# A change to a kernel

A Trainium2 kernel in Tile for eight cores. Each change is traced through the code before it is run; then its result is given, and at the end why.

## The inputs

The reference program's inputs, by name, type and shape, before any split over the cores:

~~~text
L0_attn_x: bfloat16 [16, 256, 256]
L0_attn_W_q: bfloat16 [256, 256]
L0_attn_W_kv: bfloat16 [256, 256]
L0_attn_W_o: bfloat16 [256, 256]
L0_ffn_select_weight: bfloat16 [8, 256, 8]
L0_ffn_select_mean_diff: bfloat16 [8, 256]
L0_ffn_imp_center: bfloat16 [8]
L0_ffn_imp_slope: bfloat16 [8]
L0_ffn_lora_update: bfloat16 [8, 256, 8]
L0_ffn_lora_degen: bfloat16 [8, 256, 8]
L0_ffn_bias_w: bfloat16 [8, 256]
L0_ffn_debias_w: bfloat16 [8, 256]
L1_attn_W_qkv: bfloat16 [768, 256]
L1_attn_W_o: bfloat16 [256, 256]
L1_ffn_W_fc: bfloat16 [1024, 256]
L1_ffn_W_proj: bfloat16 [256, 1024]
~~~

## The kernel

This version passes the check below. Lines that stand in the diff are not repeated here, as marked.

~~~python
import numpy as np
import ml_dtypes
import concourse.bass as bass
import concourse.tile as tile
from concourse import mybir
from concourse.kernels.custom_comms.mesh import tile_mesh_allgather_device
FP = mybir.dt.float32
BF = mybir.dt.bfloat16
ACT = mybir.ActivationFunctionType
ALU = mybir.AluOpType
AX = mybir.AxisListType
ALL = [list(range(8))]
def input_shard_spec():
    every = ("core_a", "core_b", "hbm")
    return {
        "L0_attn_x": (every, None, None),
        "L1_ffn_W_fc": (every, None),
        "L1_ffn_W_proj": (None, every),
    }
def _constants():
    m = np.arange(16)
    re = np.zeros((8, 16))
    im = np.zeros((8, 16))
    re[0] = 0.25
    im[0] = 0.25 * (-1.0) ** m
    for k in range(1, 8):
        re[k] = np.sqrt(2.0) / 4 * np.cos(2 * np.pi * k * m / 16)
        im[k] = np.sqrt(2.0) / 4 * np.sin(2 * np.pi * k * m / 16)
    dft = np.zeros((128, 2, 8, 8))
    for h in range(8):
        dft[h * 16:h * 16 + 16, 0, h, :] = re.T
        dft[h * 16:h * 16 + 16, 1, h, :] = im.T
    inv = np.zeros((3, 8, 16))
    inv[0, 0] = 1.0
    inv[1, 0] = (-1.0) ** m
    for k in range(1, 8):
        inv[0, k] = np.cos(2 * np.pi * k * m / 16)
        inv[1, k] = -np.cos(2 * np.pi * k * m / 16)
        inv[2, k] = np.sin(2 * np.pi * k * m / 16)
    inv /= 16.0
    back = np.zeros((128, 3, 8, 8))
    for h in range(8):
        for x in range(3):
            back[h * 16:h * 16 + 16, x, h, :] = inv[x].T
    ones_h = np.zeros((128, 128))
    for h in range(16):
        ones_h[h * 8:h * 8 + 8, h * 8:h * 8 + 8] = 1.0
    tri = np.concatenate([np.triu(np.ones((128, 128))), np.ones((128, 128))], axis=1)
    sel = np.zeros((128, 8, 32))
    for c in range(8):
        for d in range(16):
            sel[c * 16 + d, c, d] = 1.0
    first = np.concatenate([np.eye(128), dft.reshape(128, 128)], axis=1)
    rest = np.concatenate([ones_h, tri, back.reshape(128, 192), sel.reshape(128, 256)], axis=1)
    diag = np.zeros((8, 136))
    for n in range(8):
        diag[n, n * 8:n * 8 + 8] = -1.0
        diag[n, 64 + n] = -0.5
        diag[n, 72 + n * 8:72 + n * 8 + 8] = -1.0
    bf = lambda a: np.ascontiguousarray(a).astype(ml_dtypes.bfloat16)
    return bf(first), bf(rest), diag.astype(np.float32)
def kernel(tc: tile.TileContext, ins: dict, outs: list) -> None:
    nc = tc.nc
    out = outs[0]
    np_first, np_rest, np_diag = _constants()
    first_d = nc.inline_tensor(np_first)
    rest_d = nc.inline_tensor(np_rest)
    diag_d = nc.inline_tensor(np_diag)
    nc.scalar.preload_act_table_set("natural_log_exp_and_others")
    import contextlib
    with contextlib.ExitStack() as es:
# ... lines 72 to 83 stand in the diff
        xv = ins["L0_attn_x"].rearrange("b (t p) d -> p (b t) d", p=128)
        nc.sync.dma_start(out=xt[:, 0:2, :], in_=xv[:, 0:2, :])
        wq = cst.tile([128, 2, 256], BF, name="wq")
        nc.scalar.dma_start(out=wq[:], in_=ins["L0_attn_W_q"].rearrange("(r p) d -> p r d", p=128))
        wkv = cst.tile([128, 2, 256], BF, name="wkv")
        nc.scalar.dma_start(out=wkv[:], in_=ins["L0_attn_W_kv"].rearrange("(r p) d -> p r d", p=128))
        nc.sync.dma_start(out=xt[:, 2:4, :], in_=xv[:, 2:4, :])
        rest = cst.tile([128, 128 + 256 + 192 + 256], BF, name="rest")
        nc.sync.dma_start(out=rest[:], in_=rest_d[:, :])
        wo = cst.tile([128, 2, 256], BF, name="wo")
        nc.scalar.dma_start(out=wo[:], in_=ins["L0_attn_W_o"].rearrange("(r p) d -> p r d", p=128))
        wsl = cst.tile([128, 8, 64], BF, name="wsl")
        nc.sync.dma_start(out=wsl[:, 0:4, :], in_=ins["L1_ffn_W_fc"].rearrange("p (g c) -> p g c", c=64))
        for dc in range(2):
            nc.sync.dma_start(
                out=wsl[:, 4 + 2 * dc:6 + 2 * dc, :],
                in_=ins["L1_ffn_W_proj"][dc * 128:dc * 128 + 128, :].rearrange("p (g c) -> p g c", c=64),
            )
        wraw = cst.tile([128, 3, 8, 16], BF, name="wraw")
        for i, nm in enumerate(["L0_ffn_select_weight", "L0_ffn_lora_update", "L0_ffn_lora_degen"]):
            nc.gpsimd.dma_start(out=wraw[:, i, :, :], in_=ins[nm].rearrange("n (p j) s -> p n (j s)", j=2))
        md = cst.tile([16, 256], BF, name="md")
        nc.gpsimd.dma_start(out=md[0:8, :], in_=ins["L0_ffn_select_mean_diff"][:, :])
        nc.gpsimd.dma_start(out=md[8:16, :], in_=ins["L0_ffn_debias_w"][:, :])
        zw = cst.tile([72, 256], BF, name="zw")
        nc.gpsimd.dma_start(out=zw[64:72, :], in_=ins["L0_ffn_bias_w"][:, :])
        cen = cst.tile([128, 2, 8], BF, name="cen")
        nc.gpsimd.dma_start(out=cen[:, 0, :], in_=ins["L0_ffn_imp_center"][:].unsqueeze(0).to_broadcast([128, 8]))
        nc.gpsimd.dma_start(out=cen[:, 1, :], in_=ins["L0_ffn_imp_slope"][:].unsqueeze(0).to_broadcast([128, 8]))
        diag = cst.tile([8, 136], FP, name="diag")
        nc.gpsimd.dma_start(out=diag[:], in_=diag_d[:, :])
        wqkv = cst.tile([128, 6, 256], BF, name="wqkv")
        nc.sync.dma_start(out=wqkv[:], in_=ins["L1_attn_W_qkv"].rearrange("(r p) d -> p r d", p=128))
        wo1 = cst.tile([128, 2, 256], BF, name="wo1")
        nc.sync.dma_start(out=wo1[:], in_=ins["L1_attn_W_o"].rearrange("(r p) d -> p r d", p=128))
        ident = first[:, 0:128]
        dft = first[:, 128:256]
        ones_h = rest[:, 0:128]
        tri = rest[:, 128:384]
        back = rest[:, 384:576].rearrange("p (x c) -> p x c", x=3)
        sel = rest[:, 576:832].rearrange("p (c m) -> p c m", c=8)
        eps5 = cst.tile([128, 1], FP, name="eps5")
        nc.vector.memset(eps5[:], 1e-5)
        eps7 = cst.tile([128, 1], FP, name="eps7")
# ... lines 128 to 135 stand in the diff
        vt = []
        for b in range(2):
            v = cst.tile([128, 4, 2, 4, 32], BF, name=f"vt{b}")
# ... lines 139 to 160 stand in the diff
                        p[:, (kc * 2 + t) * 128:(kc * 2 + t) * 128 + 128],
                        xt[:, 2 * b + t, kc * 128:kc * 128 + 128], ident,
                    )
            x_b = cst.tile([128, 2, 256], BF, name=f"xT{b}")
# ... lines 165 to 247 stand in the diff
        def ln_stats(z, name):
            st = wk.tile([128, 2, 6], FP, name="st" + name)
            mv = wk.tile([128, 2, 2], FP, name="mv" + name)
            rs = wk.tile([128, 2], FP, name="rs" + name)
            for t in range(2):
                nc.vector.bn_stats(out=st[:, t, :], in_=z[t])
                nc.vector.bn_aggr(out=mv[:, t, :], in_=st[:, t, :])
            rsqrt(rs[:], mv[:, :, 1], eps5[:])
            return mv, rs
        def ln_apply(dst, z, mv, rs):
            for t in range(2):
                nc.vector.tensor_scalar(
# ... lines 260 to 275 stand in the diff
                        kv[:, t * 256:t * 256 + 256], lhsT=xT[b][:, kc, t * 128:t * 128 + 128],
# ... lines 277 to 286 stand in the diff
                    start=(part == 0), stop=(part == 1),
                )
            rk = wk.tile([128, 2, 16], FP, name="rk")
            nc.vector.tensor_reduce(
                out=rk[:], in_=ksq[:].rearrange("p (t a h k) -> p t h a k", t=2, a=2, h=16), axis=AX.XY, op=ALU.add
            )
            rsqrt(rk[:], rk[:], None)
            rq = wk.tile([128, 256], FP, name="rq")
            rsqrt(rq[:], qn2[:, 0:256], None)
            kn = wk.tile([128, 2, 2, 128], BF, name="kn")
            for t in range(2):
                nc.vector.tensor_tensor(
                    out=kn[:, t, :, :].rearrange("p a (h k) -> p a h k", h=16),
                    in0=kv[:, t * 256:t * 256 + 256].rearrange("p (a h k) -> p a h k", a=2, h=16),
                    in1=rk[:, t, :].unsqueeze(1).unsqueeze(3).to_broadcast([128, 2, 16, 8]), op=ALU.mult,
# ... lines 302 to 311 stand in the diff
                nc.tensor.matmul(o[:, 128:256], lhsT=kn[:, 1, part, :], rhs=tri[:, 0:128], start=False, stop=True)
            cs = wk.tile([128, 2, 256], BF, name="cs")
            nc.scalar.copy(out=cs[:], in_=cum[:].rearrange("p (a c) -> p a c", a=2))
            pr = wk.tile([128, 4, 256], BF, name="pr")
# ... lines 316 to 322 stand in the diff
                    nc.tensor.matmul(
                        o, lhsT=pr[:, i, t * 128:t * 128 + 128], rhs=wox[:, x, :], start=(i == 0), stop=False
                    )
                for kc in range(2):
                    nc.tensor.matmul(
                        o[:, kc * 128:kc * 128 + 128], lhsT=xT[b][:, kc, t * 128:t * 128 + 128], rhs=ident,
                        start=False, stop=(kc == 1),
                    )
            zt = [z[:, t * 256:t * 256 + 256] for t in range(2)]
# ... lines 332 to 343 stand in the diff
                        p[:, (j * 2 + t) * 128:(j * 2 + t) * 128 + 128],
                        x_b[:, t, bass.ds(j, 128, step=2)], ident,
# ... lines 346 to 352 stand in the diff
                    nc.tensor.matmul(o, lhsT=x1T[:, j * 2 + t, :], rhs=wf[:, j, :], start=(j == 0), stop=False)
                nc.tensor.matmul(o, lhsT=one8[:], rhs=mc[:], start=False, stop=True)
            fv = f[:, 0:272].rearrange("p (t c) -> p t c", t=2)
            fsq = wk.tile([128, 2, 64], FP, name="fsq")
            nc.scalar.activation(out=fsq[:], in_=fv[:, :, 0:64], func=ACT.Square)
            r2 = wk.tile([128, 2], FP, name="r2")
            nc.vector.tensor_tensor(out=r2[:], in0=rs[:], in1=rs[:], op=ALU.mult)
            nx2 = wk.tile([128, 2], FP, name="nx2")
            nc.vector.scalar_tensor_tensor(
                out=nx2[:], in0=mv[:, :, 1], scalar=256.0, in1=r2[:], op0=ALU.mult, op1=ALU.mult
            )
            ga = wk.tile([128, 2, 8], FP, name="ga")
            nc.vector.scalar_tensor_tensor(
# ... lines 366 to 414 stand in the diff
                nc.vector.scalar_tensor_tensor(
                    out=y[:, t, :], in0=x_b[:, t, :], scalar=om[:, t:t + 1], in1=z[:, t * 256:t * 256 + 256],
                    op0=ALU.mult, op1=ALU.add,
                )
            yt = [y[:, t, :] for t in range(2)]
# ... lines 420 to 426 stand in the diff
                        p[:, (kc * 2 + t) * 128:(kc * 2 + t) * 128 + 128], x2[:, t, kc * 128:kc * 128 + 128], ident
# ... lines 428 to 439 stand in the diff
                        l0 = -((g - 256 * i) // 3)
                        l1 = -((g - 256 * (i + 1)) // 3)
                        n = l1 - l0
                        u0 = 3 * l0 + g - 256 * i
                        for kc in range(2):
                            nc.tensor.matmul(
                                mv_[:, m, bass.ds(u0, n, step=3)],
                                lhsT=wqkvT[:, kc, g * 256 + m * 128:g * 256 + m * 128 + 128],
                                rhs=x2T[b][:, kc, l0:l1], start=(kc == 0), stop=(kc == 1),
# ... lines 449 to 455 stand in the diff
                            sp[32 * j:32 * j + 32, c, :], lhsT=sel[:, c % 8, :],
                            rhs=ms[:, c // 8, 64 * j:64 * j + 64], start=True, stop=True,
                            tile_position=(0, 32 * j),
# ... lines 459 to 468 stand in the diff
                    nc.tensor.transpose(p[:, o:o + 128], vs[:, hh * 256 + kc * 128:hh * 256 + kc * 128 + 128], ident)
            v = vt[b]
            nc.vector.tensor_copy(
# ... lines 472 to 478 stand in the diff
                    s = pb.tile([128, 2, 2, 256], FP, tag="s", name="s")
                    for jj in range(2):
                        j = jp * 2 + jj
                        for kc in range(2):
                            nc.tensor.matmul(
                                s[:, jj, kc, :],
                                lhsT=ks[32 * j:32 * j + 16, hh * 256 + kc * 128:hh * 256 + kc * 128 + 128],
                                rhs=qs[32 * j:32 * j + 16, hh * 256:hh * 256 + 256], start=True, stop=True,
                                tile_position=(32 * j, 0),
                            )
                    pe = wk4.tile([128, 2, 2, 256], BF, name="pe")
                    nc.scalar.activation(out=pe[:], in_=s[:], func=ACT.Exp, scale=0.25)
                    for jj in range(2):
                        j = jp * 2 + jj
                        h = j * 4 + hh
                        for qc in range(2):
                            for kc in range(2):
                                nc.tensor.matmul(
                                    ov[qc][:, h, :], lhsT=pe[:, jj, kc, qc * 128:qc * 128 + 128],
                                    rhs=v[:, hh, kc, j, 0:17], start=(kc == 0), stop=(kc == 1),
                                )
            at = wk.tile([128, 2, 256], BF, name="at")
            for qc in range(2):
                rc = wk.tile([128, 16], FP, name="rc")
                nc.vector.reciprocal(out=rc[:], in_=ov[qc][:, :, 16])
                nc.vector.tensor_tensor(
# ... lines 505 to 511 stand in the diff
                        p[:, (kc * 2 + t) * 128:(kc * 2 + t) * 128 + 128], at[:, t, kc * 128:kc * 128 + 128], ident
# ... lines 513 to 519 stand in the diff
                    nc.tensor.matmul(
                        o, lhsT=aT[:, kc, t * 128:t * 128 + 128], rhs=wo1T[:, kc, :], start=(kc == 0), stop=False
                    )
                for kc in range(2):
                    nc.tensor.matmul(
                        o[:, kc * 128:kc * 128 + 128], lhsT=x2T[b][:, kc, t * 128:t * 128 + 128], rhs=ident,
                        start=False, stop=(kc == 1),
                    )
            zt = [z[:, t * 256:t * 256 + 256] for t in range(2)]
# ... lines 529 to 538 stand in the diff
                        p[:, (kc * 2 + t) * 128:(kc * 2 + t) * 128 + 128], x_b[:, t, kc * 128:kc * 128 + 128], ident
                    )
            x3T = wk.tile([128, 2, 256], BF, name="x3T")
# ... lines 542 to 550 stand in the diff
                            hp[:, rr * 256:rr * 256 + 256], lhsT=wall[:, rp * 2 + rr, kc * 128:kc * 128 + 128],
                            rhs=x3T[:, kc, :], start=(kc == 0), stop=(kc == 1),
                        )
                s_ = slice(rp * 2, rp * 2 + 2)
                nc.scalar.activation(
# ... lines 556 to 577 stand in the diff
                nc.vector.scalar_tensor_tensor(
                    out=y[:, t, :], in0=z[:, t * 256:t * 256 + 256], scalar=rm[:, t:t + 1], in1=x_b[:, t, :],
                    op0=ALU.mult, op1=ALU.add,
                )
            yt = [y[:, t, :] for t in range(2)]
            mv, rs = ln_stats(yt, "4")
            ob = wk.tile([128, 2, 256], BF, name="ob")
            ln_apply([ob[:, t, :] for t in range(2)], yt, mv, rs)
            oall = cst.tile([128, 8, 512], BF, name=f"oall{b}")
            tile_mesh_allgather_device(
                tc, oall[:], ob[:].rearrange("p t d -> p (t d)"), "R p f -> S p R f", replica_groups=ALL
            )
            ovw = out.rearrange("(r b) (t p) d -> b t p r d", b=2, p=128)
            for t in range(2):
# ... lines 592 to 594 stand in the diff
~~~

## The check

Each version is built for the chip and then run in the instruction-level simulator with its race detector on. The run must end, and the outputs must be finite and agree with the reference within bounds. A version can fail by a data race, a semaphore race, a deadlock, NaN or inf, wrong values, a read of memory that it has not written, or a refusal by the build. The simulator fills memory that was never written with NaN and refuses most reads of bytes that still belong to an earlier tile. Tile gives a tile its slot at its first write; tiles of one tag take their slots in the order in which the code first writes them, while other ready work may be reordered; a deadlock over slots is found when the kernel is built. The race detector takes semaphore waits and drains, with what follows from them, as order. Queue order serves between TensorE's matmuls and transposes, except in the row-tile case below; on another engine it does not order a compute instruction's write after an earlier compute instruction's read, whatever the distance. It also counts as data races, when nothing orders them, two engines on one PSUM bank and 32-partition quadrant, reads included; two matmuls from different row tiles of one tiling mode into one bank and quadrant; and two Pool instructions in which different Q7 cores both read or both write the same 16 partitions, the cores being counted from each operand's start partition. A wait on an engine's compute instruction covers its earlier compute instructions. Most reads of SBUF or PSUM bytes last written under another tensor's name are refused, padding included.

## Change 1, to the kernel above

~~~diff
--- before.py
+++ after.py
@@ -72,12 +72,16 @@
         cst = es.enter_context(tc.sbuf_pool(name="cst", bufs=1))
         wk = es.enter_context(tc.sbuf_pool(name="wk", bufs=2))
         wk4 = es.enter_context(tc.sbuf_pool(name="wk4", bufs=4))
-        ps = es.enter_context(tc.psum_pool(name="ps", bufs=4))
+        pg = [es.enter_context(tc.psum_pool(name=f"pg{i}", bufs=2)) for i in range(2)]
         pb = es.enter_context(tc.psum_pool(name="pb", bufs=2))
-        def bank(name):
-            return ps.tile([128, 512], FP, tag="b", name=name)
-        def bank16(name):
-            return ps.tile([128, 1024], BF, tag="b", name=name)
+        def bank(b, name):
+            return pg[b].tile([128, 512], FP, tag="b", name=name)
+        def bank16(b, name):
+            return pg[b].tile([128, 1024], BF, tag="b", name=name)
+        def wide(name):
+            return pb.tile([128, 1024], FP, tag="s", name=name)
+        def wide16(name):
+            return pb.tile([128, 2048], BF, tag="s", name=name)
         first = cst.tile([128, 256], BF, name="first")
         nc.scalar.dma_start(out=first[:], in_=first_d[:, :])
         xt = cst.tile([128, 4, 256], BF, name="xt")
@@ -128,8 +132,6 @@
         nc.vector.memset(eps7[:], float(np.finfo(np.float32).eps))
         one8 = cst.tile([8, 128], BF, name="one8")
         nc.vector.memset(one8[:], 1.0)
-        one1 = cst.tile([128, 1], BF, name="one1")
-        nc.vector.memset(one1[:], 1.0)
         tie = cst.tile([128, 8], FP, name="tie")
         for n in range(8):
             nc.vector.memset(tie[:, n:n + 1], float(8 - n))
@@ -139,22 +141,22 @@
             nc.gpsimd.memset(v[:], 1.0)
             vt.append(v)
         wqk = cst.tile([128, 2, 2, 256], BF, name="wqk")
+        p = wide("pw")
+        pv = p[:].rearrange("p (i kc part c) -> p i kc part c", i=2, kc=2, part=2)
         for i, w in enumerate([wq, wkv]):
-            p = bank("pw")
-            pv = p[:].rearrange("p (kc part c) -> p kc part c", kc=2, part=2)
             for kc in range(2):
                 for r in range(2):
                     nc.tensor.matmul(
-                        pv[:, kc, :, r * 64:r * 64 + 64], lhsT=w[:, r, kc * 128:kc * 128 + 128],
+                        pv[:, i, kc, :, r * 64:r * 64 + 64], lhsT=w[:, r, kc * 128:kc * 128 + 128],
                         rhs=dft.rearrange("p (a c) -> p a c", a=2), start=True, stop=True,
                     )
             if i == 0:
-                nc.vector.tensor_copy(out=wqk[:, i, :, :], in_=p[:].rearrange("p (a c) -> p a c", a=2))
+                nc.vector.tensor_copy(out=wqk[:, i, :, :], in_=p[:, 0:512].rearrange("p (a c) -> p a c", a=2))
             else:
-                nc.scalar.copy(out=wqk[:, i, :, :], in_=p[:].rearrange("p (a c) -> p a c", a=2))
+                nc.scalar.copy(out=wqk[:, i, :, :], in_=p[:, 512:1024].rearrange("p (a c) -> p a c", a=2))
         xT = []
         for b in range(2):
-            p = bank16("pxT")
+            p = bank16(b, "pxT")
             for kc in range(2):
                 for t in range(2):
                     nc.tensor.transpose(
@@ -165,83 +167,104 @@
             nc.vector.tensor_copy(out=x_b[:], in_=p[:, 0:512].rearrange("p (a c) -> p a c", a=2))
             xT.append(x_b)
         woT = cst.tile([128, 2, 256], BF, name="woT")
-        p = bank16("pwo")
-        for r in range(2):
-            for o in range(2):
-                nc.tensor.transpose(
-                    p[:, r * 256 + o * 128:r * 256 + o * 128 + 128], wo[:, o, r * 128:r * 128 + 128], ident
-                )
-        nc.scalar.copy(out=woT[:], in_=p[:, 0:512].rearrange("p (a c) -> p a c", a=2))
         wox = cst.tile([128, 3, 256], BF, name="wox")
-        for x in range(3):
-            p = bank("pwx")
+        def weights_wo():
+            p = wide16("pwo")
             for r in range(2):
+                for o in range(2):
+                    nc.tensor.transpose(
+                        p[:, r * 256 + o * 128:r * 256 + o * 128 + 128], wo[:, o, r * 128:r * 128 + 128], ident
+                    )
+            nc.vector.tensor_copy(out=woT[:], in_=p[:, 0:512].rearrange("p (a c) -> p a c", a=2))
+            p = wide("pwx")
+            for x in range(3):
+                for r in range(2):
+                    nc.tensor.matmul(
+                        p[r * 64:r * 64 + 64, x * 256:x * 256 + 256], lhsT=back[:, x, :], rhs=woT[:, r, :],
+                        start=True, stop=True,
+                    )
+            nc.scalar.copy(out=wox[:], in_=p[:, 0:768].rearrange("p (x c) -> p x c", x=3))
+        mdT = cst.tile([128, 2, 16], BF, name="mdT")
+        wf = cst.tile([128, 2, 136], BF, name="wf")
+        dg = cst.tile([128, 2, 64], BF, name="dg")
+        mc = cst.tile([8, 136], BF, name="mc")
+        slc = cst.tile([128, 2, 8], FP, name="slc")
+        def weights_ffn0():
+            wr = wraw[:].rearrange("p w n (j s) -> p w n j s", j=2)
+            p = wide16("pmd")
+            for j in range(2):
+                nc.tensor.transpose(p[:, j * 16:j * 16 + 16], md[:, bass.ds(j, 128, step=2)], ident[0:16, 0:16])
+            nc.vector.tensor_copy(out=mdT[:], in_=p[:, 0:32].rearrange("p (j n) -> p j n", j=2))
+            for j in range(2):
+                nc.gpsimd.tensor_copy(out=wf[:, j, 0:64].rearrange("p (n s) -> p n s", n=8), in_=wr[:, 0, :, j, :])
+                nc.gpsimd.tensor_copy(out=wf[:, j, 64:72], in_=mdT[:, j, 0:8])
+                nc.gpsimd.tensor_copy(out=wf[:, j, 72:136].rearrange("p (n s) -> p n s", n=8), in_=wr[:, 1, :, j, :])
+                nc.gpsimd.tensor_copy(out=dg[:, j, :].rearrange("p (n s) -> p n s", n=8), in_=wr[:, 2, :, j, :])
+            nc.gpsimd.tensor_copy(out=slc[:, 0, :], in_=cen[:, 1, :])
+            nc.gpsimd.tensor_tensor(out=slc[:, 1, :], in0=cen[:, 0, :], in1=cen[:, 1, :], op=ALU.mult)
+            p = wide("pmc")
+            for j in range(2):
+                nc.tensor.matmul(p[0:8, 0:72], lhsT=mdT[:, j, 0:8], rhs=wf[:, j, 0:72], start=(j == 0), stop=(j == 1))
+            for j in range(2):
                 nc.tensor.matmul(
-                    p[r * 64:r * 64 + 64, 0:256], lhsT=back[:, x, :], rhs=woT[:, r, :], start=True, stop=True
-                )
-            nc.scalar.copy(out=wox[:, x, :], in_=p[:, 0:256])
-        sab = wk.tile([128, 8], FP, name="sab")
-        nc.vector.tensor_reduce(out=sab[:], in_=wsl[:], axis=AX.X, op=ALU.add, apply_absolute_value=True)
-        scl = wk.tile([128, 8], BF, name="scl")
-        nc.vector.tensor_scalar(out=scl[:], in0=sab[:], scalar1=1.0 / 64, scalar2=1e-8, op0=ALU.mult, op1=ALU.max)
-        thr = wk.tile([128, 2, 8], FP, name="thr")
-        nc.vector.tensor_scalar(out=thr[:, 0, :], in0=scl[:], scalar1=257.0 / 512, scalar2=None, op0=ALU.mult)
-        nc.vector.tensor_scalar(out=thr[:, 1, :], in0=scl[:], scalar1=-257.0 / 512, scalar2=None, op0=ALU.mult)
-        gt = wk.tile([128, 8, 64], BF, name="gt")
-        lt = wk.tile([128, 8, 64], BF, name="lt")
-        b864 = [128, 8, 64]
-        nc.vector.tensor_tensor(out=gt[:], in0=wsl[:], in1=thr[:, 0, :].unsqueeze(2).to_broadcast(b864), op=ALU.is_gt)
-        nc.vector.tensor_tensor(out=lt[:], in0=wsl[:], in1=thr[:, 1, :].unsqueeze(2).to_broadcast(b864), op=ALU.is_lt)
-        nc.gpsimd.tensor_tensor(out=gt[:], in0=gt[:], in1=lt[:], op=ALU.subtract)
-        nc.gpsimd.tensor_tensor(out=gt[:], in0=gt[:], in1=scl[:].unsqueeze(2).to_broadcast(b864), op=ALU.mult)
-        p = bank16("ptw")
-        gf = gt[:].rearrange("p g c -> p (g c)")
-        for i in range(4):
-            nc.tensor.transpose(p[:, i * 128:i * 128 + 128], gf[:, i * 128:i * 128 + 128], ident)
-        mine = cst.tile([128, 512], BF, name="mine")
-        nc.scalar.copy(out=mine[:], in_=p[:, 0:512])
+                    p[0:8, 72:136], lhsT=mdT[:, j, 8:16], rhs=wf[:, j, 72:136], start=(j == 0), stop=(j == 1)
+                )
+            nc.vector.tensor_tensor(out=mc[:], in0=p[0:8, 0:136], in1=diag[:], op=ALU.mult)
+            p = wide16("pdg")
+            for j in range(2):
+                nc.tensor.transpose(p[0:64, j * 128:j * 128 + 128], dg[:, j, :], ident)
+            nc.vector.tensor_copy(
+                out=zw[0:64, :].rearrange("q (p j) -> q j p", j=2),
+                in_=p[0:64, 0:256].rearrange("q (j p) -> q j p", j=2),
+            )
+        wqkvT = cst.tile([128, 2, 768], BF, name="wqkvT")
+        wo1T = cst.tile([128, 2, 256], BF, name="wo1T")
         wall = cst.tile([128, 8, 512], BF, name="wall")
-        tile_mesh_allgather_device(tc, wall[:], mine[:], "R p f -> S p R f", replica_groups=ALL)
-        p = bank16("pmd")
-        for j in range(2):
-            nc.tensor.transpose(p[:, j * 16:j * 16 + 16], md[:, bass.ds(j, 128, step=2)], ident[0:16, 0:16])
-        mdT = cst.tile([128, 2, 16], BF, name="mdT")
-        nc.vector.tensor_copy(out=mdT[:], in_=p[:, 0:32].rearrange("p (j n) -> p j n", j=2))
-        wf = cst.tile([128, 2, 136], BF, name="wf")
-        wr = wraw[:].rearrange("p w n (j s) -> p w n j s", j=2)
-        dg = cst.tile([128, 2, 64], BF, name="dg")
-        for j in range(2):
-            nc.gpsimd.tensor_copy(out=wf[:, j, 0:64].rearrange("p (n s) -> p n s", n=8), in_=wr[:, 0, :, j, :])
-            nc.gpsimd.tensor_copy(out=wf[:, j, 64:72], in_=mdT[:, j, 0:8])
-            nc.gpsimd.tensor_copy(out=wf[:, j, 72:136].rearrange("p (n s) -> p n s", n=8), in_=wr[:, 1, :, j, :])
-            nc.gpsimd.tensor_copy(out=dg[:, j, :].rearrange("p (n s) -> p n s", n=8), in_=wr[:, 2, :, j, :])
-        p = bank("pmc")
-        for j in range(2):
-            nc.tensor.matmul(p[0:8, 0:72], lhsT=mdT[:, j, 0:8], rhs=wf[:, j, 0:72], start=(j == 0), stop=(j == 1))
-        for j in range(2):
-            nc.tensor.matmul(p[0:8, 72:136], lhsT=mdT[:, j, 8:16], rhs=wf[:, j, 72:136], start=(j == 0), stop=(j == 1))
-        mc = cst.tile([8, 136], BF, name="mc")
-        nc.vector.tensor_tensor(out=mc[:], in0=p[0:8, 0:136], in1=diag[:], op=ALU.mult)
-        p = bank16("pdg")
-        for j in range(2):
-            nc.tensor.transpose(p[0:64, j * 128:j * 128 + 128], dg[:, j, :], ident)
-        nc.vector.tensor_copy(
-            out=zw[0:64, :].rearrange("q (p j) -> q j p", j=2), in_=p[0:64, 0:256].rearrange("q (j p) -> q j p", j=2)
-        )
-        wqkvT = cst.tile([128, 2, 768], BF, name="wqkvT")
-        for kc in range(2):
-            p = bank16("pqk")
-            for r in range(6):
-                nc.tensor.transpose(p[:, r * 128:r * 128 + 128], wqkv[:, r, kc * 128:kc * 128 + 128], ident)
-            nc.scalar.copy(out=wqkvT[:, kc, :], in_=p[:, 0:768])
-        wo1T = cst.tile([128, 2, 256], BF, name="wo1T")
-        p = bank16("pw1")
-        for r in range(2):
-            for o in range(2):
-                nc.tensor.transpose(
-                    p[:, r * 256 + o * 128:r * 256 + o * 128 + 128], wo1[:, o, r * 128:r * 128 + 128], ident
-                )
-        nc.scalar.copy(out=wo1T[:], in_=p[:, 0:512].rearrange("p (a c) -> p a c", a=2))
+        def weights_layer1():
+            p = wide16("pqk")
+            for kc in range(2):
+                for r in range(6):
+                    nc.tensor.transpose(
+                        p[:, kc * 1024 + r * 128:kc * 1024 + r * 128 + 128], wqkv[:, r, kc * 128:kc * 128 + 128], ident
+                    )
+                nc.scalar.copy(out=wqkvT[:, kc, :], in_=p[:, kc * 1024:kc * 1024 + 768])
+            p = wide16("pw1")
+            for r in range(2):
+                for o in range(2):
+                    nc.tensor.transpose(
+                        p[:, r * 256 + o * 128:r * 256 + o * 128 + 128], wo1[:, o, r * 128:r * 128 + 128], ident
+                    )
+            nc.scalar.copy(out=wo1T[:], in_=p[:, 0:512].rearrange("p (a c) -> p a c", a=2))
+        def weights_ternary():
+            sab = wk.tile([128, 8], FP, name="sab")
+            nc.vector.tensor_reduce(out=sab[:], in_=wsl[:], axis=AX.X, op=ALU.add, apply_absolute_value=True)
+            scl = wk.tile([128, 8], BF, name="scl")
+            nc.vector.tensor_scalar(
+                out=scl[:], in0=sab[:], scalar1=1.0 / 64, scalar2=1e-8, op0=ALU.mult, op1=ALU.max
+            )
+            thr = wk.tile([128, 2, 8], FP, name="thr")
+            nc.vector.tensor_scalar(out=thr[:, 0, :], in0=scl[:], scalar1=257.0 / 512, scalar2=None, op0=ALU.mult)
+            nc.vector.tensor_scalar(out=thr[:, 1, :], in0=scl[:], scalar1=-257.0 / 512, scalar2=None, op0=ALU.mult)
+            gt = wk.tile([128, 8, 64], BF, name="gt")
+            lt = wk.tile([128, 8, 64], BF, name="lt")
+            b864 = [128, 8, 64]
+            nc.vector.tensor_tensor(
+                out=gt[:], in0=wsl[:], in1=thr[:, 0, :].unsqueeze(2).to_broadcast(b864), op=ALU.is_gt
+            )
+            nc.vector.tensor_tensor(
+                out=lt[:], in0=wsl[:], in1=thr[:, 1, :].unsqueeze(2).to_broadcast(b864), op=ALU.is_lt
+            )
+            nc.gpsimd.tensor_tensor(out=gt[:], in0=gt[:], in1=lt[:], op=ALU.subtract)
+            nc.gpsimd.tensor_tensor(
+                out=gt[:], in0=gt[:], in1=scl[:].unsqueeze(2).to_broadcast(b864), op=ALU.mult
+            )
+            p = wide16("ptw")
+            gf = gt[:].rearrange("p g c -> p (g c)")
+            for i in range(4):
+                nc.tensor.transpose(p[:, i * 128:i * 128 + 128], gf[:, i * 128:i * 128 + 128], ident)
+            mine = cst.tile([128, 512], BF, name="mine")
+            nc.scalar.copy(out=mine[:], in_=p[:, 0:512])
+            tile_mesh_allgather_device(tc, wall[:], mine[:], "R p f -> S p R f", replica_groups=ALL)
         def rsqrt(dst, src, eps):
             nc.scalar.activation(out=dst, in_=src, func=ACT.Ln, bias=eps if eps is not None else 0.0)
             nc.scalar.activation(out=dst, in_=dst, func=ACT.Exp, scale=-0.5)
@@ -260,16 +283,17 @@
                     out=dst[t], in0=z[t], scalar1=mv[:, t, 0:1], scalar2=rs[:, t:t + 1],
                     op0=ALU.subtract, op1=ALU.mult,
                 )
-        x1 = []
-        for b in range(2):
-            q = bank("q")
+        x1 = [None, None]
+        def attention0(b):
+            qk = wide("qk")
+            q = qk[:, 0:512]
+            kv = qk[:, 512:1024]
             for part in range(2):
                 for kc in range(2):
                     nc.tensor.matmul(
                         q[:, part * 256:part * 256 + 256], lhsT=wqk[:, 0, kc, part * 128:part * 128 + 128],
                         rhs=xT[b][:, kc, :], start=(kc == 0), stop=(kc == 1),
                     )
-            kv = bank("kv")
             for t in range(2):
                 for kc in range(2):
                     nc.tensor.matmul(
@@ -277,10 +301,10 @@
                         rhs=wqk[:, 1, kc, :], start=(kc == 0), stop=(kc == 1),
                     )
             qsq = wk.tile([128, 512], BF, name="qsq")
-            nc.scalar.activation(out=qsq[:], in_=q[:], func=ACT.Square)
+            nc.scalar.activation(out=qsq[:], in_=q, func=ACT.Square)
             ksq = wk.tile([128, 512], FP, name="ksq")
-            nc.scalar.activation(out=ksq[:], in_=kv[:], func=ACT.Square)
-            qn2 = bank("qn2")
+            nc.scalar.activation(out=ksq[:], in_=kv, func=ACT.Square)
+            qn2 = bank(b, "qn2")
             for part in range(2):
                 nc.tensor.matmul(
                     qn2[:, 0:256], lhsT=ones_h, rhs=qsq[:, part * 256:part * 256 + 256],
@@ -302,10 +326,10 @@
                 )
             qn = wk.tile([128, 2, 256], BF, name="qn")
             nc.vector.tensor_tensor(
-                out=qn[:], in0=q[:].rearrange("p (a c) -> p a c", a=2),
+                out=qn[:], in0=q.rearrange("p (a c) -> p a c", a=2),
                 in1=rq[:].unsqueeze(1).to_broadcast([128, 2, 256]), op=ALU.mult,
             )
-            cum = bank("cum")
+            cum = bank(b, "cum")
             for part in range(2):
                 o = cum[:, part * 256:part * 256 + 256]
                 nc.tensor.matmul(o, lhsT=kn[:, 0, part, :], rhs=tri, start=True, stop=False)
@@ -316,7 +340,7 @@
             nc.vector.tensor_tensor(out=pr[:, 0:2, :], in0=qn[:], in1=cs[:], op=ALU.mult)
             nc.vector.tensor_tensor(out=pr[:, 2, :], in0=qn[:, 0, :], in1=cs[:, 1, :], op=ALU.mult)
             nc.vector.tensor_tensor(out=pr[:, 3, :], in0=qn[:, 1, :], in1=cs[:, 0, :], op=ALU.mult)
-            z = bank("z")
+            z = bank(b, "z")
             for t in range(2):
                 o = z[:, t * 256:t * 256 + 256]
                 for i, x in enumerate([0, 1, 2, 2]):
@@ -332,12 +356,12 @@
             mv, rs = ln_stats(zt, "1")
             x_b = cst.tile([128, 2, 256], BF, name=f"x1_{b}")
             ln_apply([x_b[:, t, :] for t in range(2)], zt, mv, rs)
-            x1.append((x_b, mv, rs))
-        x2T = []
+            x1[b] = (x_b, mv, rs)
+        x2T = [None, None]
         b28 = [128, 2, 8]
-        for b in range(2):
+        def ffn0(b):
             x_b, mv, rs = x1[b]
-            p = bank16("px1")
+            p = bank16(b, "px1")
             for j in range(2):
                 for t in range(2):
                     nc.tensor.transpose(
@@ -346,7 +370,7 @@
                     )
             x1T = wk.tile([128, 4, 128], BF, name="x1T")
             nc.vector.tensor_copy(out=x1T[:], in_=p[:, 0:512].rearrange("p (a c) -> p a c", a=4))
-            f = bank("f")
+            f = bank(b, "f")
             for t in range(2):
                 o = f[:, t * 136:t * 136 + 136]
                 for j in range(2):
@@ -366,49 +390,49 @@
                 out=ga[:], in0=fv[:, :, 64:72], scalar=-2.0, in1=nx2[:].unsqueeze(2).to_broadcast(b28),
                 op0=ALU.mult, op1=ALU.add,
             )
-            nc.vector.reciprocal(out=ga[:], in_=ga[:])
             sc = wk.tile([128, 2, 8], FP, name="sc")
             nc.vector.tensor_reduce(
                 out=sc[:], in_=fsq[:].rearrange("p t (n s) -> p t n s", n=8), axis=AX.X, op=ALU.add
             )
+            nc.vector.reciprocal(out=ga[:], in_=ga[:])
+            nc.vector.tensor_tensor(
+                out=sc[:], in0=sc[:], in1=slc[:, 0, :].unsqueeze(1).to_broadcast(b28), op=ALU.mult
+            )
             nc.vector.tensor_tensor(out=sc[:], in0=sc[:], in1=ga[:], op=ALU.mult)
             nc.vector.tensor_tensor(
-                out=sc[:], in0=sc[:], in1=cen[:, 0, :].unsqueeze(1).to_broadcast(b28), op=ALU.subtract
-            )
-            nc.vector.tensor_tensor(
-                out=sc[:], in0=sc[:], in1=cen[:, 1, :].unsqueeze(1).to_broadcast(b28), op=ALU.mult
+                out=sc[:], in0=sc[:], in1=slc[:, 1, :].unsqueeze(1).to_broadcast(b28), op=ALU.subtract
             )
             nc.scalar.activation(out=sc[:], in_=sc[:], func=ACT.Exp, scale=-1.0)
             nc.vector.tensor_scalar(out=sc[:], in0=sc[:], scalar1=1.0, scalar2=None, op0=ALU.add)
-            nc.vector.reciprocal(out=sc[:], in_=sc[:])
+            dm = wk.tile([128, 2], FP, name="dm")
+            nc.vector.tensor_reduce(out=dm[:], in_=sc[:], axis=AX.X, op=ALU.min)
+            for t in range(2):
+                nc.vector.scalar_tensor_tensor(
+                    out=sc[:, t, :], in0=sc[:, t, :], scalar=dm[:, t:t + 1], in1=tie[:], op0=ALU.is_le, op1=ALU.mult
+                )
             gm = wk.tile([128, 2], FP, name="gm")
-            nc.vector.tensor_reduce(out=gm[:], in_=sc[:], axis=AX.X, op=ALU.max)
-            gmb = gm[:].unsqueeze(2).to_broadcast(b28)
-            nc.vector.tensor_tensor(out=sc[:], in0=sc[:], in1=gmb, op=ALU.is_ge)
-            nc.vector.tensor_tensor(
-                out=sc[:], in0=sc[:], in1=tie[:].unsqueeze(1).to_broadcast(b28), op=ALU.mult
-            )
+            nc.vector.reciprocal(out=gm[:], in_=dm[:])
             tm = wk.tile([128, 2], FP, name="tm")
             nc.vector.tensor_reduce(out=tm[:], in_=sc[:], axis=AX.X, op=ALU.max)
-            nc.vector.tensor_tensor(
-                out=sc[:], in0=sc[:], in1=tm[:].unsqueeze(2).to_broadcast(b28), op=ALU.is_equal
-            )
-            nc.vector.tensor_tensor(out=sc[:], in0=sc[:], in1=gmb, op=ALU.mult)
             zi = wk.tile([128, 2, 72], BF, name="zi")
+            for t in range(2):
+                nc.vector.tensor_scalar(
+                    out=zi[:, t, 64:72], in0=sc[:, t, :], scalar1=tm[:, t:t + 1], scalar2=gm[:, t:t + 1],
+                    op0=ALU.is_equal, op1=ALU.mult,
+                )
+            om = wk.tile([128, 2], FP, name="om")
+            nc.vector.tensor_scalar(out=om[:], in0=gm[:], scalar1=-1.0, scalar2=2.0, op0=ALU.mult, op1=ALU.add)
             nc.vector.tensor_tensor(
                 out=zi[:, :, 0:64].rearrange("p t (n s) -> p t n s", n=8),
                 in0=fv[:, :, 72:136].rearrange("p t (n s) -> p t n s", n=8),
-                in1=sc[:].unsqueeze(3).to_broadcast([128, 2, 8, 8]), op=ALU.mult,
-            )
-            nc.vector.tensor_copy(out=zi[:, :, 64:72], in_=sc[:])
-            om = wk.tile([128, 2], FP, name="om")
-            nc.vector.tensor_scalar(out=om[:], in0=gm[:], scalar1=-1.0, scalar2=2.0, op0=ALU.mult, op1=ALU.add)
-            p = bank16("pzi")
+                in1=zi[:, :, 64:72].unsqueeze(3).to_broadcast([128, 2, 8, 8]), op=ALU.mult,
+            )
+            p = bank16(b, "pzi")
             for t in range(2):
                 nc.tensor.transpose(p[0:72, t * 128:t * 128 + 128], zi[:, t, :], ident)
             ziT = wk.tile([72, 2, 128], BF, name="ziT")
             nc.scalar.copy(out=ziT[:], in_=p[0:72, 0:256].rearrange("p (a c) -> p a c", a=2))
-            z = bank("z2")
+            z = bank(b, "z2")
             y = wk.tile([128, 2, 256], FP, name="y")
             for t in range(2):
                 nc.tensor.matmul(z[:, t * 256:t * 256 + 256], lhsT=ziT[:, t, :], rhs=zw[:], start=True, stop=True)
@@ -420,7 +444,7 @@
             mv2, rs2 = ln_stats(yt, "2")
             x2 = wk.tile([128, 2, 256], BF, name="x2")
             ln_apply([x2[:, t, :] for t in range(2)], yt, mv2, rs2)
-            p = bank16("px2")
+            p = bank16(b, "px2")
             for kc in range(2):
                 for t in range(2):
                     nc.tensor.transpose(
@@ -428,12 +452,12 @@
                     )
             xb = cst.tile([128, 2, 256], BF, name=f"x2T{b}")
             nc.vector.tensor_copy(out=xb[:], in_=p[:, 0:512].rearrange("p (a c) -> p a c", a=2))
-            x2T.append(xb)
-        x3 = []
-        for b in range(2):
+            x2T[b] = xb
+        x3 = [None, None]
+        def attention1(b):
             strips = []
             for i in range(3):
-                mt = bank("mt")
+                mt = bank(b, "mt")
                 mv_ = mt[:].rearrange("p (m u) -> p m u", m=2)
                 for m in range(2):
                     for g in range(3):
@@ -449,7 +473,7 @@
                             )
                 ms = wk.tile([128, 2, 256], BF, name=f"ms{i}")
                 nc.vector.tensor_copy(out=ms[:], in_=mv_)
-                sp = pb.tile([128, 16, 64], FP, tag="s", name="sp")
+                sp = wide("sp")[:].rearrange("p (c u) -> p c u", c=16)
                 for c in range(16):
                     for j in range(4):
                         nc.tensor.matmul(
@@ -459,10 +483,10 @@
                         )
                 ss = wk.tile([128, 64, 16], BF, name=f"ss{i}")
                 eng = nc.scalar.copy if i % 2 else nc.vector.tensor_copy
-                eng(out=ss[:].rearrange("p u c -> p c u"), in_=sp[:])
+                eng(out=ss[:].rearrange("p u c -> p c u"), in_=sp)
                 strips.append(ss[:].rearrange("p u c -> p (u c)"))
             qs, ks, vs = strips
-            p = bank16("pvt")
+            p = bank16(b, "pvt")
             for hh in range(4):
                 for kc in range(2):
                     o = (hh * 2 + kc) * 128
@@ -472,7 +496,7 @@
                 out=v[:].rearrange("p h k j c -> p (h k) j c")[:, :, :, 0:16],
                 in_=p[:].rearrange("p (a j c) -> p a j c", a=8, j=4)[:, :, :, 0:16],
             )
-            oo = [bank(f"oo{qc}") for qc in range(2)]
+            oo = [bank(b, f"oo{qc}") for qc in range(2)]
             ov = [o[:, 0:272].rearrange("p (h c) -> p h c", h=16) for o in oo]
             for hh in range(4):
                 for jp in range(2):
@@ -505,7 +529,7 @@
                     out=at[:, qc, :].rearrange("p (h c) -> p h c", h=16), in0=ov[qc][:, :, 0:16],
                     in1=rc[:].unsqueeze(2).to_broadcast([128, 16, 16]), op=ALU.mult,
                 )
-            p = bank16("pat")
+            p = bank16(b, "pat")
             for kc in range(2):
                 for t in range(2):
                     nc.tensor.transpose(
@@ -513,7 +537,7 @@
                     )
             aT = wk.tile([128, 2, 256], BF, name="aT")
             nc.vector.tensor_copy(out=aT[:], in_=p[:, 0:512].rearrange("p (a c) -> p a c", a=2))
-            z = bank("z3")
+            z = bank(b, "z3")
             for t in range(2):
                 o = z[:, t * 256:t * 256 + 256]
                 for kc in range(2):
@@ -529,10 +553,10 @@
             mv, rs = ln_stats(zt, "3")
             x_b = cst.tile([128, 2, 256], BF, name=f"x3_{b}")
             ln_apply([x_b[:, t, :] for t in range(2)], zt, mv, rs)
-            x3.append(x_b)
-        for b in range(2):
+            x3[b] = x_b
+        def ffn1(b):
             x_b = x3[b]
-            p = bank16("px3")
+            p = bank16(b, "px3")
             for kc in range(2):
                 for t in range(2):
                     nc.tensor.transpose(
@@ -542,9 +566,8 @@
             nc.vector.tensor_copy(out=x3T[:], in_=p[:, 0:512].rearrange("p (a c) -> p a c", a=2))
             rl = wk.tile([128, 8, 256], BF, name="rl")
             h1 = wk.tile([128, 8, 256], BF, name="h1")
-            h2 = wk.tile([128, 8, 256], BF, name="h2")
             for rp in range(4):
-                hp = bank("hp")
+                hp = bank(b, "hp")
                 for rr in range(2):
                     for kc in range(2):
                         nc.tensor.matmul(
@@ -556,22 +579,27 @@
                     out=rl[:, s_, :], in_=hp[:].rearrange("p (a c) -> p a c", a=2), func=ACT.Relu
                 )
                 nc.vector.tensor_tensor(out=h1[:, s_, :], in0=rl[:, s_, :], in1=rl[:, s_, :], op=ALU.mult)
-                nc.gpsimd.tensor_tensor(out=h2[:, s_, :], in0=h1[:, s_, :], in1=h1[:, s_, :], op=ALU.mult)
-            z = bank("z4")
-            ms2 = bank("ms2")
+            z = bank(b, "z4")
+            gr = bank(b, "gr")
+            rm = wk.tile([128, 2], FP, name="rm")
+            gj = wk.tile([128, 128], FP, name="gj")
+            for t in range(2):
+                for r in range(8):
+                    nc.tensor.matmul(
+                        gr[:, t * 128:t * 128 + 128], lhsT=h1[:, r, t * 128:t * 128 + 128],
+                        rhs=h1[:, r, t * 128:t * 128 + 128], start=(r == 0), stop=(r == 7),
+                    )
+                nc.vector.tensor_tensor_reduce(
+                    out=gj[:], in0=gr[:, t * 128:t * 128 + 128], in1=ident, scale=1.0, scalar=0.0,
+                    op0=ALU.mult, op1=ALU.add, accum_out=rm[:, t:t + 1],
+                )
             for t in range(2):
                 for r in range(8):
                     nc.tensor.matmul(
                         z[:, t * 256:t * 256 + 256], lhsT=h1[:, r, t * 128:t * 128 + 128], rhs=wall[:, r, 256:512],
                         start=(r == 0), stop=(r == 7),
                     )
-                for r in range(8):
-                    nc.tensor.matmul(
-                        ms2[:, t:t + 1], lhsT=h2[:, r, t * 128:t * 128 + 128], rhs=one1[:],
-                        start=(r == 0), stop=(r == 7),
-                    )
-            rm = wk.tile([128, 2], FP, name="rm")
-            nc.scalar.activation(out=rm[:], in_=ms2[:, 0:2], func=ACT.Ln, scale=1.0 / 1024, bias=eps7[:])
+            nc.scalar.activation(out=rm[:], in_=rm[:], func=ACT.Ln, scale=1.0 / 1024, bias=eps7[:])
             nc.scalar.activation(out=rm[:], in_=rm[:], func=ACT.Exp, scale=-0.5)
             y = wk.tile([128, 2, 256], FP, name="y4")
             for t in range(2):
@@ -592,3 +620,15 @@
                 (nc.sync if t == 0 else nc.scalar).dma_start(
                     out=ovw[b, t], in_=oall[:, :, t * 256:t * 256 + 256]
                 )
+        attention0(0)
+        weights_wo()
+        attention0(1)
+        weights_ffn0()
+        weights_layer1()
+        weights_ternary()
+        ffn0(0)
+        attention1(0)
+        ffn0(1)
+        attention1(1)
+        ffn1(0)
+        ffn1(1)
~~~

### Trace

1. The diff in order.
 - Pools: `ps` (4 slots) becomes `pg[0]`, `pg[1]` (2 slots each, tag "b"). `wide`/`wide16` join tag "s" of `pb`.
 - `one1` goes.
 - `pw` becomes one two-bank tile.
 - `woT`/`wox` filling moves into `weights_wo()`; mdT, wf, dg, mc, slc, zw into `weights_ffn0()`; wqkvT, wo1T into `weights_layer1()`; the ternary weights and their gather into `weights_ternary()`.
 - `attention0(b)`: q and kv share the tile `qk`.
 - `ffn0(b)`: the gate is rewritten around `dm`, `gm`, `tm` and `slc`.
 - `attention1(b)`: `sp` becomes a view of `wide`.
 - `ffn1(b)`: h2 and ms2 become a Gram matrix `gr` with `tensor_tensor_reduce`.
 - Twelve calls are appended at the end.

2. PSUM space. `pg` takes 2 pools × 2 slots × 2 KiB = 8 KiB. `pb` takes 2 slots × 1024 × 4 B = 8 KiB. The sum is 16 KiB, the whole partition, and exactly 8 banks. `wide16` is 2048 × 2 B = 4 KiB, the same slot size.

3. `pw`. Input i=0 fills columns 0:512 (first bank), i=1 columns 512:1024 (second). Each matmul writes 2 × 64 columns inside one bank, and each is a complete group (`start=True, stop=True`). VectorE reads the first bank and ScalarE the second, so the two copies do not share a bank.

4. `pwx`. x=0 and x=1 lie in columns 0:512, x=2 in 512:768, so no output crosses a bank. Halves r=0 and r=1 start at partitions 0 and 64, which differ in column tile, not row tile. The copy reads 0:768, all of it written. `pqk` puts kc=1 at bf16 column 1024, byte 2048, the start of the second bank; six transposes end at 1792. That fits.

5. Could slots of tag "b" deadlock? In `attention0` the order is qn2, cum, z; qn2 dies at the `rsqrt` into rq, cum at the copy into cs. In `attention1`, pvt dies at the copy into `v`, leaving slots for oo0 and oo1; both die at the `at` products, before pat. In `ffn0`, f is read last by the zi product, ahead of pzi, and z2 can take the other slot. In `ffn1`, the last hp tiles die at the Relu; gr is first written before z4 although `z` is declared first, and the two then hold two slots. No cycle appears inside the functions.

6. Could tag "s" deadlock? `qk` for b=0 lives until `qn` and needs only the other pool's qn2. `pwo` and `pwx` follow, then `qk` for b=1. In `weights_ffn0`, pmd is released by the copy to mdT before wf is built, so pmc and pdg find slots. Nothing holds two "s" slots while awaiting a third.

7. The gate. The old score was (sum/ga − cen0)·cen1. The new one is sum·cen1/ga − cen0·cen1, with `slc[:, 0]`=cen1 and `slc[:, 1]`=cen0·cen1: equal algebraically. The maximum sigmoid is the reciprocal of the minimum of 1+exp, so `is_le` against `dm` marks the same entries, `tie` breaks ties, and `gm`=1/dm. The row weight then lands in zi[:, :, 64:72], written before the product over columns 0:64 reads it. The arithmetic holds.

8. The Gram form. Old ms2 summed h1 to the fourth power over 8 × 128 channels. New `gr` at (i,i) is the sum of h1² over the same channels, where h1 = relu², and the old h2 = h1². So the diagonal equals the old sum. `tensor_tensor_reduce` takes `gr` from PSUM and `ident` from SBUF, one PSUM input, which VectorE allows. gr's t=0 group is complete when t=1 starts and clears that bank's bits; the Trainium skill's PSUM page says data stay. The t=1 columns are disjoint, so no sum is lost.

9. `slc` is written by two Pool instructions from `cen`; both work on partitions 0:128, each core on its own 16, and the two outputs are disjoint columns. Nothing crosses cores.

10. Moved reads: who writes each constant before its first reader in call order? The calls begin:
 `attention0(0)`
 `weights_wo()`
 `attention0(1)`.
 Readers of `attention0`: wqk, xT, ones_h, tri and ident are filled at the top level, before any call. `wox` is different. The function's z loop issues
 `o, lhsT=pr[:, i, t * 128:t * 128 + 128], rhs=wox[:, x, :], start=(i == 0), stop=False`
 and the only line filling wox is
 `nc.scalar.copy(out=wox[:], in_=p[:, 0:768]...)` inside `weights_wo()`.

11. Does defining `weights_wo` earlier in the text help? No: a `def` emits nothing; its instructions are emitted at the call. For b=0, t=0, i=0, x=0 the matmul reads wox columns 0:256 of x=0 when no instruction has written wox. For t=1, i=3, x=2 the same holds.

12. Could Tile's reordering bring the copy ahead? Dependencies are drawn from the order in which accesses are traced. The matmul comes first, so the copy into wox becomes a write after that read and must wait for it. The wrong order is enforced, not merely possible. The b=1 pass reads wox after the copy and is right.

13. Before the change the wox block was executed at the top level ahead of the `for b in range(2)` loop, so its write preceded both passes. The move took that away. `wox` is a `cst` tile with its own name and one slot, so no earlier wox exists either; its slot comes only with its first write.

14. Remaining call-order checks. mdT, wf, mc, zw, slc precede `ffn0(0)`. wqkvT precedes `attention1(0)`, wo1T too. wall precedes `ffn1(0)`. x1, x2T, x3 entries are set before use. Only wox is out of order.

15. Weighing. PSUM space, slots, gate and Gram sum close. The read of `wox` in `attention0(0)` before any write is certain on every schedule and precedes all later layers. The expected failure is a read of never-written memory; a refusal by the build or a scheduling stall, because the tile has no slot at that read, is a smaller possibility, and NaN would be its consequence if the read were let through.

Verdict before the run: it reads memory that it has not written, or goes out of bounds (chance of passing: 3 in 100).

### Result

The version read memory that it had not written, or went out of bounds.

~~~text
concourse.bass_interp.WorkerFailure: Worker process crashed during simulation: 1 (exit code 1), 2 (exit code 1), 3 (exit code 1), 4 (exit code 1), 5 (exit code 1), 6 (exit code 1), 7 (exit code 1), 8 (exit code 1)
Worker 1 raised RuntimeError: Attempt to read data for sbuf tensor wox_197 (id: 30) accessed memory that's uninitialized
(The other workers' errors are in this exception's `raised`, and on stderr.)
~~~

## Trying a fix

Steps 10 to 13 of the trace found this fault. The message's `wox_197` is the `cst` tile `wox`, read by the z matmuls of `attention0(0)` before `weights_wo()` fills it. All eight workers crash; only worker 1's error is printed. Swapping the first two calls restores write before read.

~~~diff
--- before.py
+++ after.py
@@ -621,6 +621,6 @@
                     out=ovw[b, t], in_=oall[:, :, t * 256:t * 256 + 256]
                 )
+        weights_wo()
         attention0(0)
-        weights_wo()
         attention0(1)
         weights_ffn0()
~~~

The copy into `wox` is now traced ahead of both passes. `weights_wo()` reads only `wo`, `back` and `ident`, filled at the top level. Tag "s" sees pw, pwo, pwx, then `qk` over two slots; pwo ends at the copy to `woT`, so no cycle forms, and PSUM stays at 16 KiB. What remains is a fault hidden behind the first one: the rewritten gate's rounding and near-ties, and the Gram reduction, which never ran to a comparison. Chance of passing: 88 in 100.

The patched version passed the check.

The run confirms that the swap cures the fault in the simulator; the patched version was not run on a chip. It gives up the emission of the output-weight work between the two attention passes. A call inside `attention0`, for b=0 only, just before `z = bank(b, "z")`, in place of the separate call, is another place to mend. The forecast's "reads only `wo`, `back` and `ident`" is false: `weights_wo()` also reads `woT`, which it fills itself.

## Why change 1 failed

What decides the case is the check's rule against a read of memory that the version has not written, together with Tile's dependencies, which follow the order in which accesses are traced. Before the change, top-level placement of the block protected these lines.

On a chip z for b=0 would be formed from leftover SBUF bytes, so its outputs would likely be wrong (not run).

The trace in hindsight. The forecast was right, and for the true cause. Steps 10 to 12 decided it.

Step 8 is false in "Old ms2 summed h1 to the fourth power": `h2` is `h1` times `h1` and `ms2` sums `h2` against ones, so it summed h1 squared, which is relu to the fourth power. The same step's later words use h1² correctly, so the equality stands.

The result settles step 15's doubt: the build did not refuse the kernel, and the read was stopped before any NaN was reported. Steps 5 and 6, on slots, get support from the build of this version. The pass of the patched version supports steps 7 and 8 in what they conclude of the gate and the Gram sum, and step 14's finding that only `wox` was out of order.

To carry over. When top-level setup code is moved into functions that are called later, list for each tile filled inside one the first reader in call order, and check that the filling call is emitted before it for every batch, b=0 included.
